# A change to a kernel

A Trainium2 kernel in raw Bass. Each change is traced through the code before it is run; then its result is given, and at the end why.

## The inputs

From the reference program:

~~~python
kernel_name = 'mk_xattn_ffn_d1_seqx_r4_b57ee9'
~~~

The reference program's inputs, by name, type and shape:

~~~text
x: float32 [32, 256, 256]
ctx_1024: float32 [32, 256, 256]
fside_Bx1xSxS2_0: float32 [32, 1, 256, 256]
L0_xattn_Wq: float32 [1024, 256]
L0_xattn_Wk: float32 [1024, 256]
L0_xattn_Wv: float32 [1024, 256]
L0_xattn_Wo: float32 [256, 1024]
L0_ffn_input_ids: int32 [2, 128]
L0_ffn_gate_w: float32 [16, 256]
L0_ffn_gate_b: float32 [16]
L0_ffn_w13: float32 [16, 256, 256]
L0_ffn_w2: float32 [16, 256, 128]
L0_ffn_w13_s: float32 [256, 256]
L0_ffn_w2_s: float32 [256, 128]
~~~

## The kernel

This version passes the check below. Parts that the changes do not touch are left out, as marked.

~~~python
from contextlib import ExitStack
import concourse.bass as bass
from concourse import mybir
F32 = mybir.dt.float32
F32R = mybir.dt.float32r
U32 = mybir.dt.uint32
I32 = mybir.dt.int32
BF16 = mybir.dt.bfloat16
ALU = mybir.AluOpType
ACT = mybir.ActivationFunctionType
AXX = mybir.AxisListType.X
P = 128
EPS = 1e-5
TOPK = 4
ROUTE_SCALE = 2.5
BIG = 3.0e38
DMA = 16
# ... lines 18 to 24 left out
GROUP_START = [sum(GROUP_BATCHES[:g]) for g in range(GROUPS + 1)]
EARLY = GROUP_START[-1] - 1
SET_BATCHES = 2
SET_TILES = SET_BATCHES * BATCH_TILES
SETS = GROUP_START[-1] // SET_BATCHES
GROUP_SETS = [n // SET_BATCHES for n in GROUP_BATCHES]
FIRST_SET = [start // SET_BATCHES for start in GROUP_START]
# ... lines 32 to 59 left out
    def tile(self, n):
        return self.tiles[n % self.size]
# ... lines 62 to 71 left out
class Shared:
    def __init__(self, ctx, nc, B, S, D, n_exp):
# ... lines 74 to 90 left out
        self.s_xnout = [sem(f"s_xnout{i}") for i in range(2)]
# ... lines 92 to 118 left out
        self.router = Router(ctx, nc, self)
# ... lines 120 to 133 left out
    def cleared_here(self, eng, s):
        eng.wait_ge(self.s_zero[s % 2], DMA * sum(self.clears_of(n) for n in range(s % 2, s + 1, 2)))
    def scattered_here(self, eng, b):
        g = sum(b >= start for start in GROUP_START[1:GROUPS])
        turns = (b - GROUP_START[g]) // 2 + 1
        eng.wait_ge(self.s_scat[g][b % 2], BATCH_TILES * TOPK * DMA * turns)
class Router:
    LEAD = N_EXPERTS // 2
    def __init__(self, ctx, nc, shared):
# ... lines 143 to 146 left out
        self.shared = shared
# ... lines 148 to 150 left out
        self.topf = sb("topf", [P, SET_TILES, TOPK])
        self.onehot = [sb(f"onehot{n}", [P, SET_TILES, TOPK, N_EXPERTS], BF16) for n in range(2)]
        self.mask = sb("mask", [P, SET_TILES + 1, N_EXPERTS], BF16)
        self.halves = sb("halves", [P, SET_TILES, 2, N_EXPERTS], BF16)
        self.prod = sb("prod", [P, SET_TILES, TOPK, N_EXPERTS])
        self.taken = sb("taken", [P, SET_TILES, TOPK])
# ... lines 157 to 164 left out
        self.found = sb("found", [P, SET_TILES, TOPK, N_EXPERTS])
        self.spot = [sb(f"spot{n}", [P, SET_TILES * TOPK]) for n in range(4)]
# ... lines 167 to 180 left out
    def choose(self, dve, s, k):
# ... lines 182 to 201 left out
        elif k == 7:
            self.chain.done(dve.tensor_copy(self.topf[:, :, :], self.topi[:, :, 0:TOPK]))
        elif k == 8:
            if s >= 2:
                dve.wait_ge(self.s_slot, s - 1)
            self.chain.done(dve.tensor_tensor(
                onehot, self.shared.iota[:, :].unsqueeze(1).unsqueeze(1).broadcast_to([P, SET_TILES, TOPK, N_EXPERTS]),
                self.topf[:, :, :].unsqueeze(3).broadcast_to([P, SET_TILES, TOPK, N_EXPERTS]), ALU.is_equal))
# ... lines 210 to 214 left out
        elif k == 11:
            self.chain.done(dve.tensor_tensor(self.prod[:, :, :, :], onehot,
                                              sc[:, :, :].unsqueeze(2).broadcast_to([P, SET_TILES, TOPK, N_EXPERTS]), ALU.mult))
# ... lines 218 to 223 left out
        else:
            dve.scalar_tensor_tensor(self.shared.weight[:, SET_TILES * s:SET_TILES * (s + 1), :], self.taken[:, :, :], ROUTE_SCALE,
                                     self.wrec[:, :].unsqueeze(2).broadcast_to([P, SET_TILES, TOPK]), ALU.mult,
                                     ALU.mult).then_inc(self.s_weight, 1)
# ... lines 228 to 244 left out
    PLACE_STEPS = 23
    def place(self, eng, chain, s, k):
        opens = s in FIRST_SET
# ... lines 248 to 257 left out
        if k == 0:
            if not opens:
                chain.done(eng.tensor_tensor(self.over[:, :], count, room, ALU.subtract))
        elif k == 1:
            chain.done(eng.tensor_scalar(self.over[:, :], count if opens else self.over[:, :], P / 2 - 0.5, ROUND_TO_TILE, ALU.add, ALU.add))
        elif k == 2:
            chain.done(eng.tensor_scalar(need, self.over[:, :], ROUND_TO_TILE, float(P) if opens else 0.0, ALU.subtract, ALU.max))
# ... lines 265 to 277 left out
        elif k == 8:
            chain.done(eng.tensor_tensor(fresh, ends, need if opens else self.used[:, :], ALU.subtract))
        elif k == 9:
            if not opens:
                chain.done(eng.tensor_tensor(gap, following, fresh, ALU.subtract))
                chain.done(eng.tensor_tensor(within, for_tiles(room), rank, ALU.subtract))
        elif k == 10:
            chain.done(eng.tensor_tensor(rank, rank, for_tiles(fresh), ALU.add))
            chain.done(eng.tensor_tensor(room, need if opens else self.used[:, :], count, ALU.subtract))
            if not opens:
                chain.done(eng.tensor_scalar(within, within, 0.0, 1.0, ALU.max, ALU.min))
                chain.done(eng.tensor_scalar(kept, need, 1.0, 1.0, ALU.min, ALU.subtract))
        elif k == 11:
            chain.done(eng.tensor_tensor(following, fresh, count, ALU.add))
            if not opens:
                chain.done(eng.tensor_tensor(within, within, for_tiles(gap), ALU.mult))
                chain.done(eng.tensor_tensor(kept, kept, gap, ALU.mult))
        elif k == 12:
            if not opens:
                chain.done(eng.tensor_tensor(rank, rank, within, ALU.add))
                chain.done(eng.tensor_tensor(following, following, kept, ALU.subtract))
        elif k == 13:
            chain.done(eng.tensor_tensor(found[:, :, :, :], self.onehot[s % 2][:, :, :, :],
                                         rank.unsqueeze(2).broadcast_to([P, SET_TILES, TOPK, N_EXPERTS]), ALU.mult))
# ... lines 302 to 304 left out
        elif k == 17:
            chain.done(eng.tensor_tensor(spot.rearrange("p (t j) -> p t j", j=TOPK), found[:, :, :, 0], found[:, :, :, 1], ALU.add))
        elif k == 18:
            chain.done(eng.tensor_scalar(tile, spot, 0.5 - P / 2, ROUND_DOWN_TILE, ALU.add, ALU.add))
            chain.done(eng.tensor_scalar(quad, spot, 0.5 - QUAD_TILES * P / 2, ROUND_DOWN_QUAD, ALU.add, ALU.add))
            chain.done(eng.tensor_scalar(four, spot, float(QUAD_TILES), None, ALU.mult))
        elif k == 19:
            chain.done(eng.tensor_scalar(tile, tile, ROUND_DOWN_TILE, 1.0 / P - QUAD_TILES, ALU.subtract, ALU.mult))
            chain.done(eng.tensor_scalar(quad, quad, ROUND_DOWN_QUAD, 1.0 - 1.0 / P, ALU.subtract, ALU.mult))
# ... lines 314 to 320 left out
    def tabulate(self, dve, g):
        ends = self.ends[:, FIRST_SET[g]:FIRST_SET[g + 1], :].rearrange("p s e -> p (s e)")
# ... lines 323 to 325 left out
        dve.wait_ge(self.s_slot, FIRST_SET[g + 1])
        for q in range(TABLE_COLUMNS[g]):
# ... lines 328 to 334 left out
            self.chain.done(dve.tensor_scalar(back, turn, ROUND_DOWN_EXPERTS, -1.0, ALU.subtract, ALU.mult))
            self.chain.here(dve)
            at = sum(TABLE_COLUMNS[:g]) + q
# ... lines 338 to 342 left out
    shared.attention_operands = operands
def emit_attention(nc, shared, block, ident_dram, gate_wT, gate_b, iota, x, ctxT, mask, wqT, wkT, wvT, woT, x2, w13_sT, w2_sT, w13T, w2T):
    B, S, D = x.shape
    INNER = wqT.shape[1]
    DH = 64
    H = INNER // DH
    NT = S // P
    NK = D // P
    NP = H // 2
    NE = INNER // P
    G = B * H
# ... lines 354 to 391 stand in the diff
    FIRST_CLEAR = 3
    with ExitStack() as ctx:
        def sb(name, shape, dt=F32):
            return ctx.enter_context(nc.sbuf_tensor(name, shape, dt))
        def sem(name):
            return ctx.enter_context(nc.semaphore(name))
        def pair_of(name, shape):
            return sb(name + "_hi", shape, F32R), sb(name + "_lo", shape, F32R)
        assert INNER == ATTENTION_WIDTH
        wq, wk = shared.wqk[0:2], shared.wqk[2:4]
# ... lines 402 to 422 left out
        x_in = Ring(x_tile, sem, "x_in", 4, [P, NT, D], F32)
        c_in = Ring(sb, sem, "c_in", 2, [P, NK, S], F32)
        m_in = Ring(sb, sem, "m_in", 2, [P, NT, S], F32)
        s_x2out = shared.s_rows_out
        assert len(s_x2out) == x_in.size
        xn = shared.rows.tile(2)
        xnT = [pair_of(f"xnT{i}", [P, NK, S]) for i in range(2)]
        cT = [pair_of(f"cT{i}", [P, NK, S]) for i in range(2)]
        V = sb("V", [P, NT, NP, 4, DH], F32R)
        att = pair_of("att", [P, NE, S])
        att_sum = [sb(f"att_sum{i}", [P, S]) for i in range(2)]
        K_HI, Q_HI, K_LO, Q_LO = range(4)
# ... lines 435 to 439 left out
        PT = [pair_of(f"PT{i}", [P, NT, S]) for i in range(PT_RING)]
        ways = shared.rows.tiles[:2] + x_in.tiles[2:0:-1] + E + [c_in.tiles[1], m_in.tiles[1]]
        left_by = {11: 0, 12: 1, 13: 2, 14: 11, 15: 12}
        ways += [ways[first] for first in (0, 1, 2, 0, 1)]
        assert len(ways) == W_O and W_V == 12
# ... lines 445 to 455 left out
        xn2 = shared.rows.tiles[:2]
# ... lines 457 to 462 left out
        assert COPIES == SET_TILES
        st62, mv2 = sb("st62", [P, NT, 6]), sb("mv2", [P, NT, 2])
        veps2, rstd2 = sb("veps2", [P, NT]), sb("rstd2", [P, NT])
        s_bn2, s_agg2, s_veps2, s_rstd2, s_xn2 = (sem(n) for n in ("s_bn2", "s_agg2", "s_veps2", "s_rstd2", "s_xn2"))
# ... lines 467 to 474 left out
        assert len(s_stage) == W_O
        s_const = sem("s_const")
        s_pj, s_hi, s_pjfree = sem("s_pj"), sem("s_hi"), sem("s_pjfree")
# ... lines 478 to 481 left out
        s_chi, s_clo = sem("s_chi"), sem("s_clo")
        uses, number = {}, {}
        def use(step, what):
            number[what] = len(number)
            uses.setdefault(step, []).append(what)
# ... lines 487 to 489 left out
        for g in range(G - H + WO_STEPS[-1] + 1):
            b, h = divmod(g, H)
            if g < G and g // 2 + QK_LEAD < G // 2:
                use(g, ("kq"[g % 2], g // 2 + QK_LEAD))
            for part, at in enumerate(WO_STEPS):
                n, late = divmod(g - at, H)
                if late == 0 and 0 <= n < B:
                    use(g, ("wo", n, part))
            if h == XT_STEP and b + 1 < B:
                use(g, ("xT", b + 1))
            if h == RT_STEP and 0 <= b - 2 < EARLY:
                use(g, ("rT", b - 2))
            ends = b - 2 == EARLY - 1
            if 0 <= b - 2 < EARLY and h == LG_STEP - (END_STEPS if ends else 0):
                use(g, ("lg", b - 2))
            if 0 <= b - 2 < EARLY and h == LT_STEP - (END_STEPS - 1 if ends else 0) and ((b - 2) % SET_BATCHES == SET_BATCHES - 1 or ends):
                use(g, ("lt", (b - 2) // SET_BATCHES))
            if g in RANKS_AT:
                use(g, ("rk", RANKS_AT.index(g)))
            for part, at in enumerate(V_STEPS):
                n, late = divmod(g - at, H)
                if late == 0 and n < B and (n or at >= 0):
# ... lines 512 to 520 left out
            for i in range(K_HERE[0], Q_HERE[0]):
                weight(i)
            for what in first[1:]:
                part(what)
            for i in range(Q_HERE[0], V_HERE[0]):
                weight(i)
        WO_LAST = 2 * NT - 1
        assert len(V_STEPS) == 2 * NT == len(WO_STEPS)
        def qk_buf(pair):
            return pair % QK_RING
        def half(a):
# ... lines 532 to 537 stand in the diff
            def load_x(n):
                if n < B:
                    if n >= x_in.size:
                        sp.wait_ge(s_x2out[n % x_in.size], DMA * (n // x_in.size))
                        sp.wait_ge(s_xn2, NT * (min(n - x_in.size, EARLY - 1) + 1))
                    sp.dma_start(x_in.tile(n)[:, :, :], x[n].rearrange("(p t) d -> p t d", p=P)).then_inc(x_in.sem(n), DMA)
            def load_context(n):
                if n < B:
                    if n >= c_in.size:
                        sp.wait_ge(s_clo, n - c_in.size + 1)
                    elif n:
                        sp.wait_ge(s_wlo, ways.index(c_in.tile(n)) + 1)
                    sp.dma_start(c_in.tile(n)[:, :, :], ctxT[n].rearrange("(p k) s -> p k s", p=P)).then_inc(c_in.sem(n), DMA)
            def load_mask(n):
                if n < B:
                    if n >= 2:
                        sp.wait_ge(s_max, H * (n - 1))
                    elif n:
                        sp.wait_ge(s_wlo, ways.index(m_in.tile(n)) + 1)
# ... lines 557 to 565 left out
            def stack(pair):
                src, to = qk_sp[qk_buf(pair)], qk_st[pair % 2]
                sp.wait_ge(s_pjfree, number[("q", pair)] + 1)
# ... lines 569 to 576 left out
            def store(b):
                sp.wait_ge(s_pjfree, number[("wo", b, WO_LAST)] + 1)
                sp.dma_start(x2[b].rearrange("(p t) d -> p t d", p=P), x_in.tile(b)[:, :, :]).then_inc(
                    s_x2out[b % x_in.size], DMA)
# ... lines 581 to 588 left out
            def store_normed(b):
                sp.wait_ge(s_xn2, NT * (b + 1))
                sp.dma_start(shared.xn_rows[b].rearrange("(p t) d -> p t d", p=P), xn2[b % 2][:, :, :]).then_inc(
                    shared.s_xnout[b % 2], DMA)
            def load_normed(b):
                sp.wait_ge(shared.s_xnout[b % 2], DMA * (b // 2 + 1))
# ... lines 595 to 607 left out
            sp.wait_ge(s_wlo, ways.index(x_in.tile(1)) + 1)
# ... lines 609 to 614 left out
            for g in steps:
                b, h = divmod(g, H)
# ... lines 617 to 626 left out
                if h == XN_OUT_STEP and 0 <= b - 2 < EARLY:
# ... lines 628 to 630 left out
                if g == SHARED_STEP - 6:
                    sp.wait_ge(s_clo, B)
                    for m, source in ((0, w13_sT.rearrange("(k p) n -> p k n", p=P)), (1, w2_sT)):
                        to = c_in.tiles[m][:, 0, :] if m else c_in.tiles[m][:, :, :]
                        sp.dma_start(to, source).then_inc(shared.s_sw, DMA)
                    sp.wait_ge(s_pj, number[("xT", B - 1)] + 1)
                    sp.dma_start(xn[:, :, :], shared.xn_rows[0].rearrange("(p t) d -> p t d", p=P)).then_inc(shared.s_first_rows[0], DMA)
                    for n in range(2):
                        kept = B - x_in.size + n
                        sp.wait_ge(s_x2out[n], DMA * (kept // x_in.size + 1))
                        sp.wait_ge(s_xn2, NT * (kept + 1))
                        sp.dma_start(x_in.tile(n)[:, :, :], shared.xn_rows[n + 1].rearrange("(p t) d -> p t d", p=P)).then_inc(
                            shared.s_first_rows[n + 1], DMA)
                if g == WEIGHTS_STEP - 4:
                    sp.wait_ge(s_pj, number[("v", B - 1, 2 * NT - 1)] + 1)
                    for n in range(2):
                        shared.load_weights(sp, n, w13T, w2T)
                if 0 <= g - WEIGHTS_STEP < 4:
                    sp.wait_ge(s_pj, number[("q", B * NP - 1)] + 1)
                    for n in range(2 * (g - WEIGHTS_STEP) + 2, 2 * (g - WEIGHTS_STEP) + 4):
                        shared.load_weights(sp, n, w13T, w2T)
                if h == CM_STEP:
                    load_context(b + 1)
                    load_mask(b + 1)
                if h == WO_STEPS[-1] - H and b:
# ... lines 656 to 658 left out
        def _(pool):
# ... lines 660 to 664 left out
            pool.wait_ge(s_qkz, 4)
            pool.memset(shared.ones[:, :], 1.0).then_inc(s_ones, 1)
            pool.wait_ge(s_ones, 1)
            pool.iota(rowcol[:, :], [[1, P]], base=0, channel_multiplier=-1,
                      allow_small_or_imprecise_dtypes=True).then_inc(s_iota, 1)
            pool.iota(shared.tile_at[:, :], [[P * P, max(TABLE_COLUMNS)]], base=0, channel_multiplier=P,
                      allow_small_or_imprecise_dtypes=True).then_inc(s_iota, 1)
            router.clear_leads(pool)
            pool.wait_ge(router.s_lead, router.LEADS)
            def split_context(b):
# ... lines 675 to 682 stand in the diff
                pool.wait_ge(s_atthi, pair + 1)
                j = pair % NP
                pool.tensor_tensor(att[1][:, j, :], att_sum[pair % 2][:, :], f32(att[0][:, j, :]), ALU.subtract).then_inc(s_attlo, 1)
            def inverse_std(b):
                pool.wait_ge(s_agg, b + 1)
                pool.tensor_scalar(veps[:, :], mv[:, :, 1], EPS, None, ALU.add).then_inc(s_veps, 1)
                pool.wait_ge(s_veps, b + 1)
                pool.tensor_tensor(rstd[:, :], veps[:, :], mhalf[:, :], ALU.pow).then_inc(s_rstd, 1)
            def inverse_std2(b):
                pool.wait_ge(s_agg2, b + 1)
# ... lines 693 to 706 stand in the diff
                    if b % SET_BATCHES == 0:
                        pool.wait_ge(router.s_slot, b // SET_BATCHES + 1)
                        shared.cleared_here(pool, b // SET_BATCHES)
                    sv.wait(pool, b)
                pool.indirect_dma_start(
                    out=shared.sorted_rows[g], out_offset=bass.IndirectOffsetOnAxis(ap=shared.slot[:, b * NT + t, j:j + 1], axis=0),
# ... lines 713 to 718 stand in the diff
                    i = wo_weight(g)
                    hi, lo = chunks[i][1]
                    pool.wait_ge(s_whi, i + 1)
                    pool.tensor_tensor(lo, staged(i), f32(hi), ALU.subtract).then_inc(s_olo, 1)
                n = g - SUM_LAG
                if n >= 0 and n % 2:
                    att_lo(n // 2)
                pool.wait_ge(s_exp, g + 1)
                pool.wait_ge(s_rinv, g + 1)
                e, r = E[g % E_RING], g % E_RING
# ... lines 729 to 742 stand in the diff
                    router.place(pool, router.placing, s, k)
                if g in scatter_at:
                    scatter(*scatter_at[g])
            for pair in range((G - SUM_LAG) // 2, G // 2):
                att_lo(pair)
        @block.tensor
        def _(pe):
            def bank(what):
                n = number[what]
                if n >= 2:
                    pe.wait_ge(s_pjfree, n - 1)
                return pj[n % 2]
            def fill(what):
# ... lines 756 to 763 left out
                elif kind == "rT":
                    pe.wait_ge(s_xn2, NT * (n + 1))
                    for t in range(NT):
                        for k in range(NK):
                            last = pe.transpose(ps[:, k * S + t * P:k * S + (t + 1) * P],
                                                xn2[n % 2][:, t, k * P:(k + 1) * P], ident[:, :])
                elif kind == "lg":
                    if n == 0:
                        pe.wait_ge(s_gatelo, 1)
                    pe.wait_ge(s_pjfree, number[("rT", n)] + 1)
# ... lines 774 to 777 left out
                elif kind == "lt":
                    pe.wait_ge(s_pjfree, number[("lg", min((n + 1) * SET_BATCHES, EARLY) - 1)] + 1)
                    last = pe.transpose(ps[:, 0:P], lgT[:, :], ident[:, :])
                elif kind == "rk":
                    last = router.ranks(pe, n, ps)
                elif kind == "v":
# ... lines 784 to 787 left out
                    for k in range(NK):
                        last = split_products(
                            pe, ps[:, :], [c[:, k, t * P:(t + 1) * P] for c in cT[n % 2]],
                            [w[:, k, half_at * 512:(half_at + 1) * 512] for w in wv], k == 0, k == NK - 1)
                elif kind == "q":
# ... lines 793 to 795 left out
                    pe.wait_ge(s_pjfree, number[("xT", b)] + 1)
# ... lines 797 to 800 left out
                elif kind == "k":
# ... lines 802 to 805 left out
                    for k in range(NK):
                        last = split_products(
                            pe, ps[:, 0:S], [w[:, k, j * P:(j + 1) * P] for w in wk],
                            [c[:, k, :] for c in cT[b % 2]], k == 0, k == NK - 1)
# ... lines 810 to 818 left out
                last.then_inc(s_pj, 1)
# ... lines 820 to 839 left out
            def values(g):
                pair, a = divmod(g, 2)
                b, j = divmod(pair, NP)
                pe.wait_ge(s_ptlo, g + 1)
                if a == 0 and j % (NP // 2) == 0:
                    pe.wait_ge(s_pjfree, number[("v", b, NT - 1 if j == 0 else 2 * NT - 1)] + 1)
                if g >= 2:
                    pe.wait_ge(s_sum, g - 1)
                for k in range(NT):
                    for part in range(2):
                        last = pe.matmul(pV[g % 2][:, 0:S], V[:, k, j, 2 * a:2 * a + 2, :],
                                         PT[g % PT_RING][part][:, k, :], start=k + part == 0, stop=k == NT - 1 and part == 1)
                last.then_inc(s_PV, 1)
# ... lines 853 to 855 left out
            for g in steps:
# ... lines 857 to 865 left out
                if 0 <= g - PV_LAG < G:
                    values(g - PV_LAG)
# ... lines 868 to 870 left out
        def _(act):
# ... lines 872 to 874 left out
            def hi_part(what):
# ... lines 876 to 878 left out
                act.wait_ge(s_pj, number[what] + 1)
                ps = pj[number[what] % 2]
                if kind == "xT":
                    if n >= 2:
                        act.wait_ge(s_pj, number[("q", (n - 1) * NP - 1)] + 1)
                    last = act.activation(xnT[n % 2][0][:, :, :], ps[:, :].rearrange("p (k s) -> p k s", k=NK), ACT.Copy)
                elif kind == "rT":
                    if n:
                        act.wait_ge(s_pj, number[("lg", n - 1)] + 1)
                    last = act.activation(xrT[0][:, :, :], ps[:, :].rearrange("p (k s) -> p k s", k=NK), ACT.Copy)
                elif kind == "v":
                    half_at, t = divmod(what[2], NT)
                    if n and t == 0:
                        act.wait_ge(s_PV, (n - 1) * H + (half_at + 1) * H // 2)
# ... lines 893 to 901 left out
            for g in steps:
# ... lines 903 to 934 left out
                if 0 <= n < G and n % 2:
# ... lines 936 to 938 left out
                    if b and j % (NP // 2) == 0:
                        act.wait_ge(s_pj, number[("wo", b - 1, NT - 1 if j == 0 else WO_LAST)] + 1)
                    act.activation(att[0][:, j, :], att_sum[pair % 2][:, :], ACT.Copy).then_inc(s_atthi, 1)
                if g == H:
# ... lines 943 to 945 left out
                if g == SHARED_STEP:
                    act.wait_ge(s_pj, number[("v", B - 1, 2 * NT - 1)] + 1)
                    act.wait_ge(shared.s_sw, 2 * DMA)
                    act.activation(shared.sw13[0][:, :, 0:2 * EXPERT_WIDTH], c_in.tiles[0][:, :, :], ACT.Copy)
                    act.activation(shared.sw13[0][:, :, 2 * EXPERT_WIDTH:], shared.gate[:, :, :], ACT.Copy)
                    act.activation(shared.sw2[0], c_in.tiles[1][:, 0, :], ACT.Copy).then_inc(shared.s_swhi, 1)
                if g in SET_FROM:
                    t = SET_FROM.index(g)
                    act.wait_ge(s_pjfree, number[("lt", t)] + 1)
                    router.exponentials(act, t)
            act.activation(shared.warm[:, :], shared.gate_b[:, 0:1], ACT.Silu).then_inc(shared.s_warm, 1)
        @block.vector
        def _(dve):
            his = [0]
            def statistics(b, t):
                if t == 0:
                    x_in.wait(dve, b)
                dve.bn_stats(st6[:, t, :], x_in.tile(b)[:, t, :]).then_inc(s_bn, 1)
# ... lines 964 to 968 left out
            def apply_norm(b, t):
                if t == 0:
                    dve.wait_ge(s_rstd, b + 1)
                    if b:
                        dve.wait_ge(s_pj, number[("xT", b - 1)] + 1)
                dve.tensor_scalar(xn[:, t, :], x_in.tile(b)[:, t, :], mv[:, t, 0:1], rstd[:, t:t + 1],
                                  ALU.subtract, ALU.mult).then_inc(s_xn, 1)
            def statistics2(b, t):
                dve.wait_ge(s_pjfree, number[("wo", b, NT + t)] + 1)
                if b and t == 0:
                    dve.wait_ge(s_xn2, NT * b)
                dve.bn_stats(st62[:, t, :], x_in.tile(b)[:, t, :]).then_inc(s_bn2, 1)
# ... lines 981 to 985 left out
            def lo_part(what):
                kind, n = what[0], what[1]
                ps = pj[number[what] % 2]
                if kind == "lg":
                    dve.wait_ge(s_pj, number[what] + 1)
                    turn, at = divmod(n, SET_BATCHES)
                    if at == 0 and turn:
                        dve.wait_ge(s_pj, number[("lt", turn - 1)] + 1)
# ... lines 994 to 996 left out
                    last.then_inc(s_pjfree, 1)
                    return
                if kind == "lt":
                    dve.wait_ge(s_pj, number[what] + 1)
                    tiles = min(SET_BATCHES, EARLY - n * SET_BATCHES) * NT
                    dve.reduce_sum(router.sc[n % 2][:, 0:tiles, :],
                                   ps[:, 0:tiles * 2 * N_EXPERTS].rearrange("p (t i e) -> p t e i", t=tiles, i=2), AXX).then_inc(s_pjfree, 1)
                    return
                if kind == "rk":
                    dve.wait_ge(s_pj, number[what] + 1)
                    router.keep_ranks(dve, n, ps).then_inc(s_pjfree, 1)
                    return
                if kind == "wo":
                    dve.wait_ge(s_pj, number[what] + 1)
                    half_at, t = divmod(what[2], NT)
                    if half_at:
                        dve.wait_ge(s_pjfree, number[("wo", n, t)] + 1)
                    xt = x_in.tile(n)[:, t, :]
                    last = dve.tensor_tensor(xt, ps[:, 0:D], xt, ALU.add)
                    last.then_inc(s_pjfree, 1)
# ... lines 1017 to 1019 left out
                if kind == "rT":
                    hi, lo = xrT
                    last = dve.tensor_tensor(lo[:, :, :], ps[:, :].rearrange("p (k s) -> p k s", k=NK), f32(hi[:, :, :]), ALU.subtract)
                elif kind == "xT":
                    hi, lo = xnT[n % 2]
                    last = dve.tensor_tensor(lo[:, :, :], ps[:, :].rearrange("p (k s) -> p k s", k=NK), f32(hi[:, :, :]), ALU.subtract)
                elif kind == "v":
                    half_at, t = divmod(what[2], NT)
                    j = half_at * NP // 2
                    hi, lo = (V[:, t, j:j + NP // 2, at, :] for at in (slice(0, 4, 3), slice(1, 3)))
                    last = dve.tensor_tensor(lo, ps[:, :].rearrange("p (j a d) -> p j a d", a=2, d=DH), f32(hi), ALU.subtract)
                else:
                    plain = qk_sp[qk_buf(n)]
                    hi, lo = (K_HI, K_LO) if kind == "k" else (Q_HI, Q_LO)
                    last = dve.tensor_tensor(plain[:, lo, :], ps[:, 0:S], f32(plain[:, hi, :]), ALU.subtract)
                last.then_inc(s_pjfree, 1)
# ... lines 1036 to 1041 left out
            def weight_lo(i):
                hi, lo = chunks[i][1]
                dve.wait_ge(s_whi, i + 1)
                dve.tensor_tensor(lo, staged(i), f32(hi), ALU.subtract).then_inc(s_wlo, 1)
# ... lines 1046 to 1051 left out
            for g in steps:
                b, h = divmod(g, H)
                if 0 <= g < G:
                    r = g % E_RING
                    dve.wait_ge(s_S, g + 1)
                    if g < E_RING:
                        dve.wait_ge(s_wlo, ways.index(E[g]) + 1)
# ... lines 1059 to 1078 left out
                if 0 <= g - T_LAG < G:
                    n = g - T_LAG
                    dve.wait_ge(s_pthi, n + 1)
                    hi, lo = PT[n % PT_RING]
                    dve.tensor_tensor(lo[:, :, :], pT[n % 2][:, :, :], f32(hi[:, :, :]), ALU.subtract).then_inc(s_ptlo, 1)
# ... lines 1084 to 1108 left out
                if g == SHARED_STEP + 1:
# ... lines 1110 to 1112 left out
                    dve.tensor_tensor(shared.sw2[1], c_in.tiles[1][:, 0, :], f32(shared.sw2[0]), ALU.subtract).then_inc(shared.s_swlo, 1)
# ... lines 1114 to 1124 left out
def emit_experts(nc, shared, block, x2, w13T, w2T, out):
    B, S, D = x2.shape
    N_EXP = w13T.shape[0]
    INTER = w2T.shape[1]
    NT, NK = S // P, D // P
    H1 = 2 * INTER
    LAST = B - 1
    router = shared.router
# ... lines 1133 to 1139 left out
    waiting = [b for b in range(B) if b not in PARKED]
    for g in range(GROUPS):
        for k in range(PAIRS_OF[g]):
            units.append(("sorted", g, k))
            while len(waiting) > ENDING and first_c[g] + k + 1 >= sorted_before(waiting[0] // SET_BATCHES) + 4 * (waiting[0] % SET_BATCHES) + 2:
                units.append(("dense", waiting.pop(0)))
# ... lines 1146 to 1156 left out
    LATE_RANKS = {SETS - 2: 0, SETS - 1: CHOOSE_AT + 9}
    LATE_PLACES, POOL_PLACES = 3, 2
    LATE_STEPS = -(-router.PLACE_STEPS // LATE_PLACES)
    POOL_STEPS = -(-router.PLACE_STEPS // POOL_PLACES)
    TABLE_AT = LATE_RANKS[SETS - 1] + LATE_STEPS + 1
    scattered = shared.scattered_before
    BATCH_STEPS, SCATTER_FROM = 4, 10
    scatter_at, fetch_at, at = {}, {}, SCATTER_FROM
# ... lines 1165 to 1184 left out
    for n, step in enumerate(gather_of):
# ... lines 1186 to 1227 left out
    with ExitStack() as ctx:
# ... lines 1229 to 1264 left out
        NXT, NGA = len(xT), len(gate_act)
        hT = [pair_of(f"ehT{n}", [P, NT, P]) for n in range(2)] + [shared.hidden_third]
        NHT = len(hT)
# ... lines 1268 to 1301 left out
        def turned(i):
            return sum(is_sorted(n) for n in range(i))
# ... lines 1304 to 1339 left out
        def _(sp):
# ... lines 1341 to 1347 left out
            def xn_stored(b):
                sp.wait_ge(shared.s_xnout[b % 2], DMA * (b // 2 + 1))
            def load_dense(b):
                m = before_last.index(b)
                if m >= NLN:
                    sp.wait_ge(s_T, worked(at_dense[before_last[m - NLN]]) + 1)
                if m == READY:
                    xn_stored(EARLY - 1 - (EARLY - 1) % 2)
                sp.wait_ge(shared.s_xnout[b % 2], DMA * (b // 2 + 1))
                sp.dma_start(x_ln[m % NLN][:, :, :], rows_of(shared.xn_rows[b])).then_inc(s_xln[m % NLN], DMA)
            def load_acc(use):
# ... lines 1359 to 1362 left out
                if acc_of[use] == NACC - 1 and acc_turn[use] == 0:
                    xn_stored(EARLY - 1 - EARLY % 2)
# ... lines 1365 to 1397 left out
            def load_to_scatter(b):
# ... lines 1399 to 1401 left out
                sp.wait_ge(shared.s_xnout[b % 2], DMA * (b // 2 + 1))
                sp.dma_start(to_scatter[n % 2][:, :, :], rows_of(shared.xn_rows[b])).then_inc(s_toscat[n % 2], DMA)
            def spread_experts(g):
                sp.wait_ge(router.s_ended, g + 1)
                for q in range(TABLE_COLUMNS[g]):
                    n, at = min(P, 2 * PAIRS_OF[g] - q * P), 2 * first_c[g] + q * P
                    column = sum(TABLE_COLUMNS[:g]) + q
                    sp.dma_start(expert_of[0:1, at:at + n], shared.ended[0:n, column:column + 1]).then_inc(s_et[g], DMA)
            attention_done(sp)
            for i in STEPS:
                if is_a("dense", i + 5) and not is_last(i + 5) and before_last.index(units[i + 5][1]) >= READY:
# ... lines 1413 to 1418 left out
                if i == TABLE_AT + 1:
# ... lines 1420 to 1433 left out
        def _(pool):
# ... lines 1435 to 1440 left out
            def split_second(e):
# ... lines 1442 to 1444 left out
                pool.tensor_tensor(split2(e, 1), shared.raw_weights(e)[1], f32(split2(e, 0)), ALU.subtract).then_inc(s_w2lo, 1)
# ... lines 1446 to 1448 left out
            def scatter(b, t, j):
                g = sum(b >= start for start in GROUP_START[1:GROUPS])
                n = b - scattered
                if t + j == 0:
                    if b % SET_BATCHES == 0:
                        pool.wait_ge(router.s_slot, b // SET_BATCHES + 1)
                        shared.cleared_here(pool, b // SET_BATCHES)
# ... lines 1456 to 1479 left out
            for i in STEPS:
# ... lines 1481 to 1485 left out
                if 0 <= at < POOL_STEPS:
                    if at == 0:
                        pool.wait_ge(s_placed, 1)
                    for k in range(POOL_PLACES * at, min(POOL_PLACES * (at + 1), router.PLACE_STEPS)):
                        router.place(pool, router.placing, SETS - 2, k)
                if i in scatter_at or i in gathers_at:
                    keep_pace(i)
                for b, t, j in scatter_at.get(i, ()):
# ... lines 1494 to 1497 left out
        def _(pe):
            def transposed(i):
# ... lines 1500 to 1502 left out
                    rows = xn_last
                elif u[0] == "dense":
                    m = before_last.index(u[1])
                    pe.wait_ge(s_xln[m % NLN], DMA * (m // NLN + 1))
                    rows = x_ln[m % NLN]
                else:
                    c = sorted_number(i)
                    q = c // 2
                    pe.wait_ge(s_xg[q % NXG], DMA * (q // NXG + 1))
                    rows = xg[q % NXG][:, quad_tiles(c), :]
# ... lines 1513 to 1518 stand in the diff
                last.then_inc(s_T, 1)
            experts = {}
            def gate_up(i):
                u, w = units[i], worked(i)
                pe.wait_ge(s_xlo, w + 1)
                if w >= 2:
                    pe.wait_ge(s_hid, w - 1)
                if u[0] == "dense":
                    if i == 0:
                        pe.wait_ge(shared.s_swlo, 1)
# ... lines 1529 to 1539 left out
                else:
# ... lines 1541 to 1545 left out
                    if k2 % 2 == 0:
                        _, values = nc.values_load_multi_w_load_instructions(
                            expert_of[0:1, 2 * (first_c[g] + k2):2 * (first_c[g] + k2) + 4], engines=[pe.engine], min_val=0, max_val=N_EXP - 1,
                            skip_runtime_bounds_check_because="held below the number of experts")
                        for n2 in range(4):
                            experts[g, 2 * k2 + n2] = values[n2]
# ... lines 1552 to 1568 left out
            def down(i):
# ... lines 1570 to 1572 left out
                done_d, done_s = (sum(is_a(kind, n) for n in earlier) for kind in ("dense", "sorted"))
# ... lines 1574 to 1587 left out
            for i in STEPS:
# ... lines 1589 to 1596 left out
                for s, at in LATE_RANKS.items():
                    if i == at:
                        router.ranks(pe, s, pR).then_inc(s_rank, 1)
        @block.scalar
        def _(act):
            ATTENTION_INPUT_FROM = 6
            def weight_hi(e):
                shared.weights_here(act, e)
                if e == ATTENTION_INPUT_FROM:
                    for n in range(4):
                        act.wait_ge(shared.s_rows_out[n], DMA * (B // 4))
# ... lines 1608 to 1622 left out
            def keep_logits(i):
                w = worked(i)
                act.wait_ge(s_GU, w + 1)
                act.activation(router.sc[SET % 2][:, NT:2 * NT, :], pR[:, 0:NT * N_EXP].rearrange("p (t e) -> p t e", t=NT), ACT.Copy).then_inc(s_lg, 1)
# ... lines 1627 to 1649 left out
            for i in STEPS:
# ... lines 1651 to 1664 left out
                if i == CHOOSE_AT:
                    act.wait_ge(s_lg, 1)
                    router.exponentials(act, SET)
        @block.vector
        def _(dve):
# ... lines 1670 to 1674 left out
            def weight_lo(e):
                dve.wait_ge(s_whi, e + 1)
                dve.tensor_tensor(split13(e, 1), shared.raw_weights(e)[0], f32(split13(e, 0)), ALU.subtract).then_inc(s_w13lo, 1)
# ... lines 1678 to 1686 left out
            def shift():
                dve.wait_ge(s_norm, INVERSE)
                dve.scalar_tensor_tensor(nmr[:, :], mv[:, :, 0], -1.0, rstd[:, :], ALU.mult, ALU.mult).then_inc(s_norm, 1)
            def x_lo(i):
# ... lines 1691 to 1694 left out
                hi, lo = xT[w % NXT]
                dve.tensor_tensor(lo[:, :, :], pT[w % 2][:, :, :], f32(hi[:, :, :]), ALU.subtract).then_inc(s_xlo, 1)
            def hidden(i):
                w = worked(i)
                dve.wait_ge(s_act, w + 1)
                dve.tensor_tensor(gate_act[w % NGA][:, :, :], up_part(i), gate_act[w % NGA][:, :, :], ALU.mult).then_inc(s_hid, 1)
            def hidden_lo(i):
                w = worked(i)
                dve.wait_ge(s_hhi, w + 1)
                hi, lo = hT[w % NHT]
                dve.tensor_tensor(lo[:, :, :], hidden_source(i), f32(hi[:, :, :]),
                                  ALU.subtract).then_inc(s_hlo, 1)
# ... lines 1707 to 1714 left out
            def combine(n, part):
# ... lines 1716 to 1718 left out
                if part:
                    dve.wait_ge(s_chain, half_of[n])
                    for j in range(TOPK // 2, TOPK):
                        last = dve.scalar_tensor_tensor(row, cbuf[n % NCB][:, j, :], shared.weight[:, n, j:j + 1], row, ALU.mult, ALU.add)
                        if j < TOPK - 1:
# ... lines 1724 to 1726 left out
                dve.wait_ge(s_cg[n % NCB], TOPK * DMA * (n // NCB + 1))
                if joins[b] and at_dense[b] + 5 <= gather_of[n] + COMBINE:
                    dve.wait_ge(s_yde, turn_of[b] + 1)
                if t == 0:
                    acc_here(dve, use)
                    dve.wait_ge(router.s_weight, b // SET_BATCHES + 1)
                for j in range(TOPK // 2):
                    last = dve.scalar_tensor_tensor(row, cbuf[n % NCB][:, j, :], shared.weight[:, n, j:j + 1], row, ALU.mult, ALU.add)
# ... lines 1735 to 1740 left out
            for i in STEPS:
# ... lines 1742 to 1765 left out
                for turn, (s, at) in enumerate(LATE_RANKS.items()):
                    if i == at:
                        dve.wait_ge(s_rank, turn + 1)
                        router.keep_ranks(dve, s, pR).then_inc(s_placed, 1)
                        dve.wait_ge(s_placed, turn + 1)
                        if s == SETS - 1:
                            dve.wait_ge(router.s_slot, s)
# ... lines 1773 to 1779 left out
def program(nc, ins, out):
    B, S, D = ins["x"].shape
    n_exp = ins["gate_wT"].shape[1]
    x2 = nc.dram_tensor("x_plus_attention", [B, S, D], F32, kind="Internal").ap()
    comb = nc.dram_tensor("combination_weights", [B, n_exp, S], F32, kind="Internal").ap()
    with ExitStack() as ctx:
        shared = Shared(ctx, nc, B, S, D, n_exp)
# ... lines 1787 to 1789 left out
def kernel(**inputs):
# ... lines 1791 to 1808 left out
    ins = {n: nc.dram_tensor(f"in_{n}", a.shape, mybir.dt.from_np(a.dtype), kind="ExternalInput").ap()
# ... lines 1810 to 1814 left out
~~~

## The check

Each version is built for the chip and then run in the instruction-level simulator with its race detector on. The run must end, and the outputs must be finite and agree with the reference within bounds. A version can fail by a data race, a semaphore race, a deadlock, NaN or inf, wrong values, a read of memory that it has not written, or a refusal by the build. The simulator fills memory that was never written with NaN and refuses most reads of bytes that still belong to an earlier tile.

## Change 1, to the kernel above

~~~diff
--- before.py
+++ after.py
@@ -354,38 +354,42 @@
     EXP_LAG, T_LAG, PV_LAG, SUM_LAG = 1, 3, 4, 5
     E_RING, PT_RING, QK_RING = 5, 3, 3
     QK_LEAD = QK_RING - 1
-    CM_STEP, CS_STEP = 1, 3
-    BN_STEPS, AG_STEP, XN_STEPS, XT_STEP = (0, 2), 4, (6, 8), 9
+    CM_STEP, CS_STEPS = 1, (3, 5)
+    BN_STEPS, AG_STEP, XN_STEPS, XT_STEP = (0, 2), 4, (8, 9), 10
     V_STEPS = (12 - H, 13 - H, 4, 5)
-    WO_STEPS = (14, H, H + 6, H + 8)
-    BN2_STEPS, AG2_STEP, XN2_STEP, XN_OUT_STEP, RT_STEP, LG_STEP, LT_STEP = (10, 11), 12, 13, 0, 2, 7, 8
+    WO_STEPS = (15, H + 1, H + 7, H + 9)
+    BN2_STEPS, AG2_STEP, XN2_STEPS, XN_OUT_STEP, RT_STEP, LG_STEP, LT_STEP = (10, 11), 12, (13, 15), 4, 3, 6, 8
     END_STEPS = 2
     router = shared.router
     SET_FROM = [(SET_BATCHES * s + SET_BATCHES + 1) * H + LT_STEP + 1 for s in range(SETS - 1)]
-    RANK_STEP = 10
+    RANK_STEP = 11
     RANKS_AT = [(SET_BATCHES * s + SET_BATCHES + 2) * H + RANK_STEP for s in range(EARLY_SETS)]
     CHOICE_AT = {10: (0,), 11: (1,), 13: (2, 3), 14: (4,), 15: (5, 6), 17: (7, 8), 19: (11,), 21: (9,), 22: (10,), 23: (12, 13), 24: (14, 15)}
     def choice_start(s):
         return (SET_BATCHES * s + SET_BATCHES + 1) * H
-    PLACES = 2
+    PLACES = {3: 2, 5: 2, 6: 3, 7: 2, 8: 1, 11: 2, 12: 3, 13: 2, 14: 3, 15: 2, 16: 1}
+    PLACED = max(PLACES) + 1
+    assert sum(PLACES.values()) == router.PLACE_STEPS
     place_at = {}
     for s in range(EARLY_SETS):
-        for k in range(router.PLACE_STEPS):
-            place_at.setdefault(RANKS_AT[s] + 1 + k // PLACES, []).append((s, k))
-    SCATTER_STEPS = 1.9
-    scatter_at, step = {}, 0.0
+        k = 0
+        for later, some in PLACES.items():
+            place_at[RANKS_AT[s] + later] = [(s, n) for n in range(k, k + some)]
+            k += some
+    SCATTER_STEPS = 2
+    scatter_at, step = {}, 0
     for b in range(EARLY_SETS * SET_BATCHES):
-        step = max(step, RANKS_AT[b // SET_BATCHES] + 2 + (router.PLACE_STEPS - 1) // PLACES)
+        step = max(step, RANKS_AT[b // SET_BATCHES] + PLACED)
         if step + SCATTER_STEPS * BATCH_TILES * TOPK >= G:
             break
         for n in range(BATCH_TILES * TOPK):
-            scatter_at[int(step)] = (b, n // TOPK, n % TOPK)
+            scatter_at[step] = (b, n // TOPK, n % TOPK)
             step += SCATTER_STEPS
     scattered = 1 + max(b for b, t, j in scatter_at.values())
     reload_at = {step - 8: b for step, (b, t, j) in scatter_at.items() if t + j == 0}
     shared.scattered_before = scattered
     assert len(scatter_at) == scattered * BATCH_TILES * TOPK and len(reload_at) == scattered and max(scatter_at) < G
-    TABLE_AT = RANKS_AT[FIRST_SET[1] - 1] + 4 + (router.PLACE_STEPS - 1) // PLACES
+    TABLE_AT = RANKS_AT[FIRST_SET[1] - 1] + PLACED + 3
     SHARED_STEP = G - H + V_STEPS[-1] + 3
     WEIGHTS_STEP = G - 4
     clear_after = [(s, n) for s in range(SETS) for n in range(units_filled(s) - shared.clears_of(s), units_filled(s))]
@@ -532,6 +536,7 @@
             return slice(a * DH, (a + 1) * DH)
         def stacked_here(eng, pair, a):
             eng.wait_ge(s_qkst[pair % 2][a], 2 * DMA * (pair // 2 + 1))
+        shared.banks_read = [(s_pjfree, max(n for n in number.values() if n % 2 == i) + 1) for i in range(2)]
         shared.finished = [(s_pj, len(number)), (shared.s_warm, 1), (router.s_weight, SETS - 1), (s_attlo, G // 2)]
         @block.sync
         def _(sp):
@@ -675,8 +680,9 @@
                 if b >= 2:
                     pool.wait_ge(s_pj, max(number[("k", b * NP - NP - 1)], number[("v", b - 2, 2 * NT - 1)]) + 1)
                 c_in.wait(pool, b)
+                pool.tensor_copy(cT[b % 2][0][:, :, :], c_in.tile(b)[:, :, :]).then_inc(s_chi, 1)
+            def split_context_low(b):
                 hi, lo = cT[b % 2]
-                pool.tensor_copy(hi[:, :, :], c_in.tile(b)[:, :, :]).then_inc(s_chi, 1)
                 pool.wait_ge(s_chi, b + 1)
                 pool.tensor_tensor(lo[:, :, :], c_in.tile(b)[:, :, :], f32(hi[:, :, :]), ALU.subtract).then_inc(s_clo, 1)
             def att_lo(pair):
@@ -693,14 +699,14 @@
                 pool.tensor_scalar(veps2[:, :], mv2[:, :, 1], EPS, None, ALU.add).then_inc(s_veps2, 1)
                 pool.wait_ge(s_veps2, b + 1)
                 pool.tensor_tensor(rstd2[:, :], veps2[:, :], mhalf[:, :], ALU.pow).then_inc(s_rstd2, 1)
-            def apply_norm2(b):
-                pool.wait_ge(s_rstd2, b + 1)
-                if b >= 2:
-                    pool.wait_ge(shared.s_xnout[b % 2], DMA * (b // 2))
-                    pool.wait_ge(s_pj, number[("rT", b - 2)] + 1)
-                for t in range(NT):
-                    pool.tensor_scalar(xn2[b % 2][:, t, :], x_in.tile(b)[:, t, :], mv2[:, t, 0:1], rstd2[:, t:t + 1],
-                                       ALU.subtract, ALU.mult).then_inc(s_xn2, 1)
+            def apply_norm2(b, t):
+                if t == 0:
+                    pool.wait_ge(s_rstd2, b + 1)
+                    if b >= 2:
+                        pool.wait_ge(shared.s_xnout[b % 2], DMA * (b // 2))
+                        pool.wait_ge(s_pj, number[("rT", b - 2)] + 1)
+                pool.tensor_scalar(xn2[b % 2][:, t, :], x_in.tile(b)[:, t, :], mv2[:, t, 0:1], rstd2[:, t:t + 1],
+                                   ALU.subtract, ALU.mult).then_inc(s_xn2, 1)
             def scatter(b, t, j):
                 g = sum(b >= start for start in GROUP_START[1:GROUPS])
                 if t + j == 0:
@@ -713,6 +719,7 @@
                     in_=sv.tile(b)[:, t, :], in_offset=None).then_inc(shared.s_scat[g][b % 2], DMA)
             inverse_std(0)
             split_context(0)
+            split_context_low(0)
             for g in range(G):
                 b, h = divmod(g, H)
                 if wo_weight(g) is not None:
@@ -729,14 +736,16 @@
                 for t in range(NT):
                     last = pool.tensor_scalar(e[:, t, :], e[:, t, :], rinv[:, r, t:t + 1], 1.0, ALU.mult, ALU.mult)
                 last.then_inc(s_norm, 1)
-                if h == CS_STEP and b + 1 < B:
+                if h == CS_STEPS[0] and b + 1 < B:
                     split_context(b + 1)
+                if h == CS_STEPS[1] and b + 1 < B:
+                    split_context_low(b + 1)
                 if h == AG_STEP and b + 1 < B:
                     inverse_std(b + 1)
                 if h == AG2_STEP and 0 <= b - 1 < EARLY:
                     inverse_std2(b - 1)
-                if h == XN2_STEP and 0 <= b - 1 < EARLY:
-                    apply_norm2(b - 1)
+                if h in XN2_STEPS and 0 <= b - 1 < EARLY:
+                    apply_norm2(b - 1, XN2_STEPS.index(h))
                 for s, k in place_at.get(g, ()):
                     if k == 0:
                         pool.wait_ge(s_pjfree, number[("rk", s)] + 1)
@@ -1513,6 +1522,8 @@
                 w = worked(i)
                 if w >= 2:
                     pe.wait_ge(s_xlo, w - 1)
+                else:
+                    pe.wait_ge(*shared.banks_read[w])
                 for t in range(NT):
                     for k in range(NK):
                         last = pe.transpose(pT[w % 2][:, k, t * P:(t + 1) * P], rows[:, t, k * P:(k + 1) * P], shared.ident[:, :])
~~~

### Trace

1. The hunks in order.
- Schedule constants: `CS_STEPS`, `XN_STEPS`, `XT_STEP`, `WO_STEPS`, `XN2_STEPS`, `XN_OUT_STEP`, `RT_STEP`, `LG_STEP` and `RANK_STEP` move. `PLACES` becomes a table, `SCATTER_STEPS` becomes 2, and `TABLE_AT` moves. Touched: order in the two `pj` banks, placing buffers, scatter order.
- `shared.banks_read`: two pairs on `s_pjfree`.
- `split_context` is cut in two: `cT`, `s_chi`, `s_clo`.
- `apply_norm2(b, t)`: `xn2`, `s_xn2`.
- Pool calls move accordingly.
- Expert PE: the first two `transposed` calls wait on `banks_read[w]`.

2. Sizes. The 512-column V halves and `V_STEPS` of length `2 * NT` fit INNER = 1024, H = 16, NP = 8, NT = 2. `ps[:, :]` viewed as `(k s)` fits NK = 2.

3. Uses per step in a middle batch: k or q at every h; wo at 15, 1, 7, 9; xT at 10; rT at 3; lg at 6; lt at 8; rk at 11; v at 4, 5, 12, 13. No step has more than two. `number` follows this list automatically, and `bank` waits `s_pjfree >= n - 1`, so bank reuse stays guarded whatever the order.

4. Does wo come before its inputs? Part 0 at 15 needs pairs 0..3; pair 3 is produced at n = 7, so at step 12. Part 2 at H+7 needs pair 7, at n = 15, step H+4. The att overwrite for the next batch's pair 0 is at H+6 and waits wo part 1 (H+1). Pair 4 at H+14 waits part 3 (H+9). Every wait points backward.

5. Can VectorE wait on itself? `statistics2(b, t)` waits `number[("wo", b, NT + t)]`, which `lo_part` on the same queue increments. For t=0 at H+10 the part is at H+7; for t=1 at H+11 it is at H+9. The call site of `lo_part` is left out; a lag of one step fits the gap of two. Step 10 does not wait for the step-9 part, so the suspected gap of one was a misreading of `NT + t`.

6. The x path. `apply_norm` at 8 and 9 has `s_rstd` from pool step 4. xT at 10 follows the second tile by one step, the old spacing. q of the next batch starts at step 13 (pair g//2+2) and waits `s_pjfree` of xT.

7. Context split. At h=3 the hi copy runs after `c_in.wait` and the `s_pj` wait that frees both halves of `cT[b % 2]`. At h=5 the low part waits `s_chi >= b+1`, so it reads a landed hi. `load_context` refills the slot only after `s_clo`, still incremented by the low part. Batch 0 calls both in sequence. The next batch's k and v start at h=12. No access loses its order.

8. `apply_norm2`. The waits sit in t=0 (step 13), and t=1 (step 15) follows on the same queue. Could `mv2` or `rstd2` change in between? The next `statistics2` waits `s_xn2 >= NT*b`, so aggregation and the next `inverse_std2` follow both tiles. Readers rT and `store_normed` wait `NT*(n+1)` or `NT*(b+1)`, hence both tiles; rT is at the next batch's h=3 and the store at h=4. `xn2[b % 2]` is rewritten after `s_xnout` reaches `DMA*(b//2)` and after rT of b-2. Only one store per `s_xnout` semaphore is therefore in flight, as the Trainium skill's DMA page asks.

9. SP blocking. `load_x` now waits for a pool event at h=15 rather than 13. Its issue step is left out. Pool step 15 needs the scores of pair 7, whose k and q are filled at h=10 and 11, ahead of it, so no printed line makes a cycle.

10. rT, lg, lt. Usual order is 3, 6, 8. For the ending batch, lg is at 4 and lt at 7, with rT at 3. PE waits `s_pjfree` of rT for lg and of lg for lt; all numbers ascend. `b = B`, h = 4 and 7 lie inside the use loop, which runs to G+9.

11. Placing. The sum is 2+2+3+2+1+2+3+2+3+2+1 = 23 = `PLACE_STEPS`; k runs 0..22 once each and `PLACED` = 17. The rank of set s is at (2s+4)H+11, and placing is from +3 to +16, so it ends at (2s+4)H+27. With late sets SETS-2 and SETS-1, the last early set would be SETS-3, ending at (B-1)H+11, inside `range(G)`. `EARLY_SETS` itself is left out.

12. Overlap of placing with choice. Choice of s+1 starts at (2s+5)H+10, and placing of s ends at (2s+5)H+11, so they now overlap by two steps. Which buffers are shared? Placing reads `onehot[s % 2]`; choice writes the other slot, at +17, behind `s_slot`. `prod` and `topf` are written late in the choice. `placing` is a chain separate from `self.chain`. The first choice steps' operands are left out; no printed line shows a shared one.

13. Rank buffer. `keep_ranks` of s+1 comes 32 steps after that of s, and placing of s ends after 16. VectorE's `s_pthi` waits carry the pool's normalisation from about three steps earlier, so the order holds with ample margin.

14. Scatters. One batch takes 16 steps, two take 32 = the rank period; keys are 2 apart and unique. Starts are at (2s+4)H+28, one step after placing ends, behind `s_slot`. For either parity the start is (b+4)H+28, and adding 16 stops at b = B-6, so `scattered` = B-6. The old 1.9 spacing also breaks at b = B-6: for even b, 23+15.2 past (b+4)H. The asserts hold and the expert phase sees the same count. Reloads at start-8 come well after `store_normed` at (b+2)H+4.

15. `TABLE_AT` = rank+20, after placing's +16; `tabulate` waits `s_slot` anyway.

16. `banks_read`. Each number gets one `s_pjfree` increment (wo, lt, lg, rk and the tail of `lo_part`), all on VectorE, in order, total N. The waits are N-1 and N in some order, reachable without expert work. At the tail wo part 2 and lt are at G+7 and wo part 3 at G+9, so the last reads lie in both banks. PE writing a bank while VectorE reads it would be a collision by the Trainium skill's PSUM page; `pe.wait_ge(*shared.banks_read[w])` closes that for w = 0 and 1, provided `pT[w]` lies on `pj[w]`; the allocation is left out. Later w follow `s_xlo`. `s_pjfree` outlives its block the way `s_pj` in `shared.finished` already does.

17. Forecast. No fault is found. The riskiest new access is the expert transposes into banks that the last attention reads still use, closed by the `banks_read` wait. Remaining risk is in unprinted uses of the moved steps: the `lo_part` call site and early choice operands. A pass is forecast.

Verdict before the run: it passes the check (chance of passing: 80 in 100).

### Result

The version passed the check. It also gave the right result on a Trainium2 chip.

## Why change 1 passed

A near version failed with a data race:

~~~text
PsumBankConflict: PSUM bank conflict (core 0): PE WRITE(epT1) and the earlier DVE READ(pj1) both use PSUM bank 1, partitions 0-31, and nothing orders them: the earlier instruction is DVE instruction #5151 and engine PE is only synchronized with DVE instructions through #5150.
Prior Instruction I-40924 : DVE TensorTensor wait:S[s_pjfree]>=887 out=[dt.float32@x_in3_set+256:[[512, 128], [1, 256]]] in=[dt.float32@pj1_set:[[512, 128], [1, 256]], dt.float32@x_in3_set+256:[[512, 128], [1, 256]]] op=AluOpType.add  update:S[s_pjfree]++1
[cut]
~~~

From that version to this one:

~~~diff
--- before.py
+++ after.py
@@ -537,4 +537,5 @@
         def stacked_here(eng, pair, a):
             eng.wait_ge(s_qkst[pair % 2][a], 2 * DMA * (pair // 2 + 1))
+        shared.banks_read = [(s_pjfree, max(n for n in number.values() if n % 2 == i) + 1) for i in range(2)]
         shared.finished = [(s_pj, len(number)), (shared.s_warm, 1), (router.s_weight, SETS - 1), (s_attlo, G // 2)]
         @block.sync
@@ -1522,4 +1523,6 @@
                 if w >= 2:
                     pe.wait_ge(s_xlo, w - 1)
+                else:
+                    pe.wait_ge(*shared.banks_read[w])
                 for t in range(NT):
                     for k in range(NK):
~~~

The weak place is the hand-over of PSUM bank 1. The last attention use is output-projection part 3, whose VectorE add reads `pj1` into `x_in3`; the second expert unit's transposes write `epT1` in the same bank. `transposed` waits on `s_xlo` only from `w >= 2`, and in `shared.finished` the pair `(s_pj, len(number))` counts TensorE's products, not VectorE's reads. The near version's message names exactly that pair: the add #5151, with PE synchronized only through #5150.

Here `banks_read` takes the highest use number of each parity plus one, and `pe.wait_ge(*shared.banks_read[w])` waits for it on `s_pjfree`, which that add increments. For `w` = 1 this covers #5151.

Likely, `(router.s_weight, SETS - 1)` covered it in the starting kernel. With B twice SETS, the last early choice ends at G-H+24 = G+8, and part 3 also stood at G+8; the change moves part 3 to G+9. The call sites are left out, so this is inferred.

The rule, from the message and the Trainium skill's PSUM page: TensorE and VectorE must be ordered per bank and quadrant. The page says an overlap raises `PSUM_COLLISION`; the near version on a chip was not run.

The trace in hindsight. The forecast was right. Step 16 decided it: it saw last reads in both banks and closed them with `banks_read`. The message settles its proviso for the second unit: `epT1` and `pj1` share PSUM bank 1. The add waits for 887, so part 1 has number 886 and part 3 an odd one, as the bank shows. The trace did not note that moving part 3 from G+8 to G+9 likely takes it past the last `s_weight` increment. Steps 5, 9, 11 and 12 rested partly on left-out lines; the pass shows no fault there in the simulator.

To carry over. When a schedule change moves the last PSUM read of one phase, check that the next phase's first TensorE writes wait on the reader's semaphore for that bank, rather than on the matmul count or on another event that used to come later.
